# A change to a kernel

A Trainium2 kernel in raw Bass. Each change is traced through the code before it is run; then its result is given, and at the end why.

## The inputs

From the reference program:

~~~python
kernel_name = 'mk_prb_d2_jaxref_r8_318fe0'
~~~

The reference program's inputs, by name, type and shape:

~~~text
L0_attn_x: float32 [8, 256, 128]
L0_attn_gamma: float32 [1, 1, 128]
L0_attn_beta: float32 [1, 1, 128]
L0_attn_w_qkv: float32 [128, 384]
L0_attn_w_out: float32 [128, 128]
L0_attn_b_out: float32 [128]
L0_ffn_norm_scale: float32 [128]
L0_ffn_w_router: float32 [8, 128]
L0_ffn_w_up: float32 [8, 512, 128]
L0_ffn_w_down: float32 [8, 128, 256]
L1_attn_gamma: float32 [128]
L1_attn_w_q: float32 [128, 1024]
L1_attn_w_kv: float32 [128, 2048]
L1_attn_null_kv: float32 [16, 4, 64]
L1_attn_q_scale: float32 [64]
L1_attn_k_scale: float32 [64]
L1_attn_w_out: float32 [1024, 128]
L1_ffn_gate_w: float32 [8, 128]
L1_ffn_w13_weight: float32 [8, 512, 128]
L1_ffn_w2_weight: float32 [8, 128, 256]
~~~

## The kernel

This version passes the check below. Parts that the changes do not touch are left out, as marked.

~~~python
from contextlib import ExitStack
import numpy as np
import concourse.bass as bass
from concourse import mybir
F32 = mybir.dt.float32
F32R = mybir.dt.float32r
F16 = mybir.dt.float16
U32 = mybir.dt.uint32
ALU = mybir.AluOpType
ACT = mybir.ActivationFunctionType
AX = mybir.AxisListType
P = 128
B, S, D = 8, 256, 128
T = S // P
TILES = B * T
E = 8
# ... lines 17 to 19 left out
H1, DH1 = 16, 64
HD1 = H1 * DH1
HP = H1 // 2
# ... lines 23 to 27 left out
HALF = 8
STEPS = T * HP
NS = B * STEPS
NULL_PARTS = (0, 32, 64)
NULL_ROWS = 96
FAR = 1e38
FMAX = float(np.finfo(np.float32).max)
PAIRS = (2 * TILES + E) // 2
SLOTS = 2 * PAIRS
# ... lines 37 to 43 left out
        self.sem, self.names, self.per = sem, list(names), len(names)
# ... lines 45 to 50 left out
def build(nc, x, w_small, w_up0, w_dn0, w_qk1, w_v1, w_out1, w_up1, w_dn1, null_k, null_v, consts, distance, out):
    ctx = ExitStack()
    with ctx:
        def sb(name, shape, dt=F32):
            return ctx.enter_context(nc.sbuf_tensor(name, shape, dt))
        def sem(name):
            return ctx.enter_context(nc.semaphore(name))
        def progress(name, names):
            return Progress(sem(name), names)
# ... lines 60 to 68 left out
        wout1 = sb("wout1", [P, HP, D])
# ... lines 70 to 78 left out
        ident, ones, head_mask, below, iota_neg, restart, tile_marks, slot_marks, lanes, tokens = (
            cols(cst, CONST, n) for n in ("ident", "ones", "head_mask", "below", "iota_neg", "restart", "tiles", "slots", "lanes", "tokens"))
# ... lines 81 to 96 left out
        lg = sb("lg", [P, TILES, E])
# ... lines 98 to 104 left out
        before = sb("before", [P, 2 * E])
# ... lines 106 to 108 left out
        base = sb("base", [P, E])
        place = sb("place", [P, E, TILES])
# ... lines 111 to 119 stand in the diff
        slot_expert = [sb(f"slot_expert{i}", [1, SLOTS], U32) for i in range(2)]
        rho = sb("rho", [P, 2, TILES])
        share = sb("share", [P, 5, TILES])
# ... lines 123 to 127 left out
        moe_buf = sb("moe_buf", [P, 2560])
        rows_in = [moe_buf[:, i * 256:(i + 1) * 256].rearrange("p (t d) -> p t d", t=2) for i in range(4)]
        rows_out = [moe_buf[:, i * 256:(i + 1) * 256].rearrange("p (t d) -> p t d", t=2) for i in range(4, 6)]
        hidT = [moe_buf[:, i * 512:(i + 1) * 512].rearrange("p (a q) -> p a q", a=4) for i in range(3, 5)]
# ... lines 132 to 134 left out
        tile_in = [moe_buf[:, i * D:(i + 1) * D] for i in range(4)]
# ... lines 136 to 142 left out
        o_half = [qs_all[:, i * 512:(i + 1) * 512] for i in range(2)]
# ... lines 144 to 165 left out
        oT = sb("oT", [P, 4, P])
# ... lines 167 to 175 left out
        def vk_parts(g):
            return vk(g).rearrange("p (a t c) -> p a t c", a=2, t=T)
# ... lines 178 to 185 stand in the diff
        nk_sq = sq[0:NULL * H1, 0:2 * DH1].rearrange("p (a d) -> p a d", a=2)
        def flat(t):
# ... lines 188 to 191 left out
        def raw_up(layer, c):
            if layer == 0:
                return bias[:].rearrange("p h n -> p (h n)")[:, c * QUARTER:(c + 1) * QUARTER]
            return moe_buf[:, c % 2 * QUARTER:(c % 2 + 1) * QUARTER]
# ... lines 196 to 200 left out
        b_prT, b_y = b_rest[:, 0:512], b_rest[:, 512:1024]
        b_pv, b_front = b_last[:, 0:512], b_last[:, 512:1024]
# ... lines 203 to 207 left out
        b_null, b_op = b_sim[0][0:NULL_ROWS, 3 * P:4 * P], b_sim[1][:, 3 * P:4 * P]
# ... lines 209 to 212 left out
        b_hidT, b_rows = b_prT, b_y
# ... lines 214 to 227 left out
        xf_set, keep_set, acc_set = sem("xf_set"), sem("keep_set"), sem("acc_set")
# ... lines 229 to 235 stand in the diff
            sem(n) for n in ("x1_first", "x1_set", "x1_stats", "x1_aggr", "x1_var", "x1_r", "x1_rho", "xn_set"))
        xn_turned, xnT_set, logit1_set = sem("xn_turned"), sem("xnT_set"), sem("logit1_set")
# ... lines 238 to 244 stand in the diff
        mix_dve = {n: sem(f"mixdve_{n}") for n in ("nkmax", "rksum", "qsT", "ctxT", "add")}
# ... lines 246 to 255 left out
        pe_sim, pe_prT, pe_pv, pe_pnT, pe_pvn, pe_oT, pe_op = (
            sem(f"pe_{n}") for n in ("sim", "prT", "pv", "pnT", "pvn", "oT", "op"))
        dve_sim, dve_null, dve_pnh, dve_pnT, dve_rl, dve_norm, dve_oT, dve_add = (
            sem(f"dve_{n}") for n in ("sim", "null", "pnh", "pnT", "rl", "norm", "oT", "add"))
# ... lines 260 to 262 left out
        def unit_vectors(engine, n):
            w, t, g = piece_of(n)
            part = qk[:, w, t, g * 512:g * 512 + 512].rearrange("p (h d) -> p h d", h=HALF)
            norms = rn[:, w, t, g * HALF:(g + 1) * HALF]
            engine.tensor_tensor(part, part, norms.unsqueeze(2).to_broadcast([P, HALF, DH1]), ALU.mult).then_inc(unit, 1)
# ... lines 268 to 273 left out
        def quad_at(s, late):
            m, off = divmod(s - late, 4)
# ... lines 276 to 281 stand in the diff
        T1_AT = STEPS - 11
# ... lines 283 to 289 left out
        def tiles_before(s):
            return sum(at < s for at in TILE_AT)
        def turned_back(s):
            return sum(at <= s for at in BACK_AT)
# ... lines 294 to 296 left out
                    step(s)
# ... lines 298 to 307 stand in the diff
        LOGITS_AT = [2, 6, 13, 15, 23, 24, 25, 26]
# ... lines 309 to 312 left out
        SOURCE0 = 2 * STEPS + 6
        CHUNK = 4
        CHUNKS = 2 * TILES // CHUNK
        def route_at(s):
            return [r for r in range(15) if s == ROUTE0 + 2 * r // 3]
        GROUP_ENDS = (0, 1, 2, 4, B)
# ... lines 319 to 330 stand in the diff
            spare = [*(prb[i][:].rearrange("p a n -> p (a n)") for i in (1, 2)), th[0][:], th[1][:]]
            room = th[q // 2 % 2][:] if layer else spare[q // 2]
            return room[:, q % 2 * LANE_WORDS:(q % 2 + 1) * LANE_WORDS].bitcast(F16).rearrange("p (c r) -> p c r", c=CHUNK)
        def chunks_at(s):
            return [2 * (s - SOURCE0 - 2) + k for k in range(2) if 0 <= s - SOURCE0 - 2 < CHUNKS // 2]
        def half_tiles(h):
            return slice(h * TILES // 2, (h + 1) * TILES // 2)
        block = ctx.enter_context(nc.Block())
        @block.sync
        def _(sp):
# ... lines 341 to 349 left out
            for row in NULL_PARTS:
                sp.dma_start(raw_nv[row:row + NULL * HALF].rearrange("p a d -> p (a d)"), null_v).then_inc(nv_in, 16)
            sp.dma_start(flat(down), w_dn0).then_inc(dn0_in, 16)
            sp.dma_start(wv1[:], w_v1).then_inc(wv_in, 16)
            sp.dma_start(wout1[:].rearrange("p h c -> p (h c)"), w_out1).then_inc(wout_in, 16)
# ... lines 355 to 363 left out
            for i in range(2):
                sp.wait_ge(rows_stored[i], PAIRS_STORED)
# ... lines 366 to 383 left out
        def _(pool):
# ... lines 385 to 393 left out
            def output_bias(at):
# ... lines 395 to 397 left out
                nc.gpsimd.tensor_tensor(acc_all[:, at:at + 4], acc_all[:, at:at + 4], b_out.unsqueeze(1).to_broadcast([P, 4, D]), ALU.add)\
                    .then_inc(bias_added, 1)
            def sorted_tile(layer, i, at, room, sem):
                nc.gpsimd.indirect_dma_start(out=room, out_offset=None, in_=normal_rows[layer],
                                             in_offset=bass.IndirectOffsetOnAxis(ap=source[layer][:, at:at + 1], axis=0)).then_inc(sem, 16)
# ... lines 403 to 409 stand in the diff
            for s in range(PAIRS):
# ... lines 411 to 413 left out
                if s == 9:
                    pool.wait_ge(null_dve, 3)
# ... lines 416 to 422 stand in the diff
            pool.wait_ge(nv_in, 48)
            low = slice(NULL_PARTS[2], NULL_PARTS[2] + NULL * HALF)
            nc.gpsimd.tensor_tensor(nvbd[low], raw_nv[low], nvbd[low].bitcast(F32), ALU.subtract).then_inc(nv_set, 1)
            def take_rows(b):
                if b == 0:
                    pool.wait_ge(nv_set, 1)
                    for i in range(2):
                        pool.wait_ge(rows_stored[i], PAIRS_STORED)
# ... lines 431 to 437 left out
            def row_roots(g):
                tiles = group_tiles(g)
                pool.wait_ge(x1_var, 2 * g + 2)
                nc.gpsimd.tensor_tensor(rowr[:, 0:2, tiles], rowvar[:, 0:2, tiles],
                                        halves[:, 0:1].unsqueeze(2).to_broadcast([P, 2, tiles.stop - tiles.start]), ALU.pow).then_inc(x1_r, 1)
# ... lines 443 to 477 left out
                    x1_normal(s - 18)
# ... lines 479 to 487 stand in the diff
                    for i in range(4):
                        sorted_tile(1, i, i, tile_in[i % 4], rows_loaded[i % 4])
                for i in tile_at(s, 1):
                    if i + 4 < TILES1:
                        pool.wait_ge(tile_pe["turn"], i + 1)
                        sorted_tile(1, i + 4, i + 4, tile_in[i % 4], rows_loaded[i % 4])
            def take_tiles(s):
                p = s - TAKE_TILES
                if p == 0:
                    for i in range(2):
                        pool.wait_ge(rows_stored[i], PAIRS_STORED + 16 * ((TILES1 + 1 - i) // 2))
# ... lines 499 to 509 left out
        def _(act):
# ... lines 511 to 514 left out
            def turned(g):
                act.wait_ge(z_turned, g + 1)
                nc.scalar.activation(zT[:, g], turn_ring[g % 4][:, 0:S], ACT.Copy).then_inc(zT_set, 1)
# ... lines 518 to 521 left out
            def split_up(layer, c):
                act.wait_ge(up1_in[c] if layer else up0_in, 16)
                if layer:
                    nc.scalar.activation(quarter(up_h, c), raw_up(1, c), ACT.Copy).then_inc(up_hi[1], 1)
                else:
# ... lines 527 to 533 stand in the diff
            row_sds(1)
            for c in range(2):
# ... lines 536 to 542 left out
            act.wait_ge(*ROUTED("gap"))
            nc.scalar.activation(share[:, 1], share[:, 0], ACT.Exp).then_inc(gap_exp, 1)
# ... lines 545 to 548 left out
            def biases(heads):
                act.wait_ge(dist_in, 16)
                act.wait_ge(up_lo[0], 4)
                for h in heads:
                    nc.scalar.activation(bias[:, h], dist, ACT.Copy, scale=slopes()[h]).then_inc(bias_set, 1)
            def mixing(tick):
                for g in batch_in(tick - 1):
# ... lines 556 to 558 left out
                    nc.scalar.activation(vk(g), mix_bank[g], ACT.Copy).then_inc(mix_act["vk"], 1)
                for g in batch_in(tick - 3):
# ... lines 561 to 563 left out
                    nc.scalar.activation(mix[g % 2][:], mix_bank[g][:, P:P + D], ACT.Copy).then_inc(mix_act["mix"], 1)
# ... lines 565 to 572 left out
            def split_qk(n):
                act.wait_ge(wqk_in, 16)
                c = slice(n * HD1, (n + 1) * HD1)
                nc.scalar.activation(wqk_h[:, c], raw_qk[:, c], ACT.Copy).then_inc(wqk_hi, 1)
            def null_values():
                act.wait_ge(nv_in, 48)
                act.wait_ge(nv_zero, 1)
                for row in NULL_PARTS:
                    rows = slice(row, row + NULL * HALF)
                    nc.scalar.activation(nvbd[rows], raw_nv[rows], ACT.Copy).then_inc(nv_high, 1)
            def pair_input(s):
# ... lines 584 to 586 left out
                nc.scalar.activation(pair_h[s % 2][:], pair_T[s % 2][:, 0:2 * P], ACT.Copy).then_inc(pair_act["xh"], 1)
# ... lines 588 to 592 left out
            def pair_hidden(s):
# ... lines 594 to 596 left out
                nc.scalar.activation(hidT[s % 2].rearrange("p a q -> p (a q)"), b_hidT, ACT.Copy).then_inc(pair_act["hidT"], 1)
            def pair_out(s):
# ... lines 599 to 601 left out
                nc.scalar.activation(rows_out[s % 2].rearrange("p t d -> p (t d)"), b_rows[:, 0:2 * D], ACT.Copy).then_inc(pair_act["out"], 1)
# ... lines 603 to 626 left out
            def attention_rows(s):
                for b in batch_at(s, T1_AT):
# ... lines 629 to 631 left out
                    nc.scalar.activation(xaT[b % 2][:], b_T1, ACT.Copy, scale=gamma1).then_inc(act_xaT, 1)
# ... lines 633 to 635 left out
                    nc.scalar.activation(xa_h[:], xaT[b % 2][:], ACT.Copy).then_inc(act_xa_h, 1)
            def front(s):
                for m in piece_at(s, PROJ_AT):
# ... lines 639 to 643 left out
                    nc.scalar.activation(part, b_front, ACT.Copy).then_inc(act_proj, 1)
# ... lines 645 to 660 left out
                for m in quad_at(s, V_AT):
# ... lines 662 to 666 left out
                    nc.scalar.activation(v[:, t, g * 512:g * 512 + 512], b_y, ACT.Copy, scale=rho[:, 0, T * b + t:T * b + t + 1]).then_inc(act_v, 1)
            def tile_parts(s):
# ... lines 669 to 673 left out
                for i in done:
                    act.wait_ge(tile_pe["down"], i + 1)
                    if i >= 2:
                        act.wait_ge(rows_stored[i % 2], PAIRS_STORED + 16 * (i // 2))
                if hidden or done:
                    slot = hidden[0] % 2 if hidden else (done[0] + 1) % 2
                    part = slice(0 if hidden else HID, HID + D if done else HID)
                    nc.scalar.activation(tile_back[slot][:, part], b_up[:, part], ACT.Copy).then_inc(tile_act["back"], 1)
# ... lines 682 to 686 left out
                for i in tile_at(s, 1):
# ... lines 688 to 690 left out
                    nc.scalar.activation(xf_h[:, i % 2 * P:(i % 2 + 1) * P], b_tile, ACT.Copy).then_inc(tile_act["xh"], 1)
            def router_inputs(s):
                for b in [b for b in range(B) if s == LOGITS_AT[b]]:
# ... lines 694 to 696 left out
                    nc.scalar.activation(th[b % 2][:, 0:S], b_up[:, 0:S], ACT.Copy).then_inc(xnT_set, 1)
# ... lines 698 to 712 left out
            def values(s):
                for k in step_at(s, 1):
# ... lines 715 to 718 left out
                    nc.scalar.activation(prT[k % 3][:, :, 0:n], b_prT[:, 0:2 * n].rearrange("p (a n) -> p a n", a=2),
                                         ACT.Copy).then_inc(act_prT, 1)
            all_steps(tile_parts, scores, router_inputs, route1, front, values, attention_rows, late_mixing)
        @block.vector
        def _(dve):
# ... lines 724 to 781 left out
            def best_of(layer, tag, src, val, hit, n=E):
# ... lines 783 to 785 left out
                nc.vector.tensor_tensor(hit[:], src[:], along(val, n), ALU.is_equal).then_inc(*f(f"hit{tag}"))
                dve.wait_ge(*ROUTED(f"hit{tag}", layer))
                nc.vector.tensor_tensor(hit[:], hit[:], over_tiles(iota_neg[:, 0:n], n), ALU.mult).then_inc(*f(f"named{tag}"))
            def first_of(layer, tag, hit, name, pick, n=E):
# ... lines 790 to 793 left out
                nc.vector.tensor_tensor(pick[:], over_tiles(iota_neg[:, 0:n], n), along(name, n), ALU.is_equal).then_inc(*f(f"pick{tag}"))
                dve.wait_ge(*ROUTED(f"pick{tag}", layer))
            def without(layer, tag, dst, pick, src):
                nc.vector.scalar_tensor_tensor(out=dst[:], in0=pick[:], scalar=-FMAX, in1=src[:], op0=ALU.mult, op1=ALU.add)\
                    .then_inc(*routes[layer](tag))
# ... lines 799 to 804 left out
            def bases(layer):
                f = routes[layer]
                dve.wait_ge((counted, counted1)[layer], 1)
                nc.vector.tensor_copy(before[:], (b_count, b_gate)[layer][:, COUNT0[layer]:COUNT0[layer] + 2 * E]).then_inc(*f("before"))
                dve.wait_ge(*ROUTED("before", layer))
                nc.vector.tensor_tensor(fill[:], before[:, E:2 * E].unsqueeze(2).to_broadcast([P, E, TILES]),
                                        tile_marks.unsqueeze(1).to_broadcast([P, E, TILES]), ALU.is_gt).then_inc(*f("fill"))
# ... lines 812 to 818 left out
                nc.vector.scalar_tensor_tensor(out=base[:], in0=base[:], scalar=float(P), in1=before[:, 0:E], op0=ALU.mult, op1=ALU.add)\
                    .then_inc(*f("first"))
            def places(layer):
                f = routes[layer]
                dve.wait_ge(*ROUTED("first", layer))
                nc.vector.tensor_tensor(rank[:], rank[:], base[:].unsqueeze(2).to_broadcast([P, E, TILES]), ALU.add).then_inc(*f("place"))
# ... lines 825 to 832 left out
            def where(layer):
                f = routes[layer]
                flat_pos = pos[layer][:].rearrange("p k i -> p (k i)")
                dve.wait_ge(*ROUTED("pos", layer))
# ... lines 837 to 858 stand in the diff
                else:
                    dve.wait_ge(lanes_read, CHUNKS)
                nc.vector.tensor_copy(source[layer][:], b_source[layer]).then_inc(*routes[layer]("source"))
            def slots(layer):
                f = routes[layer]
                nc.vector.tensor_tensor(past[:], upto[0:1].unsqueeze(1).to_broadcast([1, SLOTS, E]),
                                        slot_marks[0:1].unsqueeze(2).to_broadcast([1, SLOTS, E]), ALU.is_le).then_inc(*f("past"))
                dve.wait_ge(*ROUTED("past", layer))
                nc.vector.tensor_reduce(slotf[:], past[:], AX.X, ALU.add).then_inc(*f("slotf"))
                dve.wait_ge(*ROUTED("slotf", layer))
                nc.vector.tensor_scalar(slot_expert[layer][:], slotf[:], float(E - 1), None, ALU.min).then_inc(*f("slots"))
# ... lines 870 to 873 left out
            nc.vector.tensor_tensor(lg[:], b_logit[:, 0:TILES * E].rearrange("p (i e) -> p i e", e=E), along(ratio[:], E), ALU.mult)\
                .then_inc(*routes[0]("lg"))
            dve.wait_ge(*ROUTED("lg"))
            best_of(0, 0, lg, best[:, 0], hit)
            first_of(0, 0, hit, which[:, 0], pick[0])
            without(0, "rest", lg2, pick[0], lg)
            best_of(0, 1, lg2, best[:, 1], hit)
            first_of(0, 1, hit, which[:, 1], pick[1])
            nc.vector.tensor_tensor(share[:, 0], best[:, 1], best[:, 0], ALU.subtract).then_inc(*routes[0]("gap"))
            ranks(0)
# ... lines 884 to 896 stand in the diff
                dve.wait_ge(*ROUTED("den"))
                nc.vector.reciprocal(share[:, 3], share[:, 2]).then_inc(*routes[0]("w0"))
                dve.wait_ge(*ROUTED("w0"))
                nc.vector.tensor_tensor(share[:, 4], share[:, 3], share[:, 1], ALU.mult).then_inc(*routes[0]("w1"))
                dve.wait_ge(*ROUTED("w1"))
                nc.vector.tensor_scalar(half_share[0][:], share[:, 3:5], 0.5, None, ALU.mult).then_inc(*routes[0]("share"))
# ... lines 903 to 1036 left out
            def route1_part(p):
                f = routes[1]
                if p == 0:
                    dve.wait_ge(logit1_set, B)
                    nc.vector.tensor_copy(lg[:], b_gate[:, 0:TILES * E].rearrange("p (i e) -> p i e", e=E)).then_inc(*f("lg"))
                    dve.wait_ge(*ROUTED("lg", 1))
                    nc.vector.tensor_reduce(best[:, 0], lg[:], AX.X, ALU.max).then_inc(*f("top"))
                    dve.wait_ge(*ROUTED("top", 1))
                    nc.vector.tensor_tensor(lg2[:], lg[:], along(best[:, 0], E), ALU.subtract).then_inc(*f("shift"))
                if p == 2:
                    dve.wait_ge(shift_exp, 1)
                    nc.vector.tensor_reduce(best[:, 0], lg2[:], AX.X, ALU.add).then_inc(*f("sum"))
                    dve.wait_ge(*ROUTED("sum", 1))
                    nc.vector.reciprocal(best[:, 1], best[:, 0]).then_inc(*f("rsum"))
                    dve.wait_ge(*ROUTED("rsum", 1))
                    nc.vector.tensor_tensor(lg[:], lg2[:], along(best[:, 1], E), ALU.mult).then_inc(*f("prob"))
                if p == 3:
                    dve.wait_ge(*ROUTED("prob", 1))
                    nc.vector.tensor_reduce(grp[:], lg[:].rearrange("p i (g e) -> p i g e", g=GROUPS), AX.X, ALU.max).then_inc(*f("grp"))
# ... lines 1056 to 1085 left out
                if p == 15:
                    nc.vector.tensor_tensor(share[:, 0], best[:, 0], best[:, 1], ALU.add).then_inc(*f("den"))
                    dve.wait_ge(*ROUTED("den", 1))
                    nc.vector.reciprocal(share[:, 1], share[:, 0]).then_inc(*f("rden"))
                    dve.wait_ge(*ROUTED("rden", 1))
                    for k in range(2):
                        ins = nc.vector.scalar_tensor_tensor(out=half_share[1][:, k], in0=best[:, k], scalar=0.5, in1=share[:, 1],
                                                             op0=ALU.mult, op1=ALU.mult)
                    ins.then_inc(*f("share"))
            def route1(s):
                for r in route_at(s):
# ... lines 1097 to 1106 stand in the diff
                    nc.vector.tensor_copy(lanes_room, b_lanes).then_inc(lanes_copied, 1)
                if s == SOURCE0 + 7:
                    sources(1)
                    route1_part(15)
            def front(s):
# ... lines 1112 to 1116 left out
                for m in piece_at(s, SUM_AT):
# ... lines 1118 to 1120 left out
                    part = ss[:, w, t, g * HALF:(g + 1) * HALF]
                    nc.vector.tensor_reduce(part, sq[:].rearrange("p (h d) -> p h d", h=HALF), AX.X, ALU.add).then_inc(dve_ss, 1)
# ... lines 1123 to 1139 left out
            def last_rows(s):
                p = s - TAKE_TILES - 2
                if p % 2 == 0 and 0 <= p < 2 * B:
                    b = p // 2
                    mine = acc_all[:, T * b:T * b + T]
                    dve.wait_ge(rows_taken[b % 2], ROWS_TAKEN + 16 * 2 * T * (b // 2 + 1))
                    done = sum(4 * m + 10 <= s for m in range(4 * b + 4))
# ... lines 1147 to 1154 left out
            def scores(s):
                for m in quad_at(s, 7):
                    tile, first = m // 2 % T, m % 2 * HALF
                    dve.wait_ge(act_exp, 8 * m + 8)
                    heads8 = rl[:, tile, first:first + HALF]
                    nc.vector.reciprocal(heads8, lsum[:, tile, first:first + HALF]).then_inc(dve_rl, 1)
                    dve.wait_ge(dve_rl, m + 1)
# ... lines 1162 to 1169 stand in the diff
                    if k == 0:
                        dve.wait_ge(bias_set, H1)
# ... lines 1172 to 1179 left out
                for m in quad_at(s, 5):
                    dve.wait_ge(pe_pnT, m + 1)
                    if m:
                        dve.wait_ge(pe_pvn, m)
                    nc.vector.tensor_copy(pnT[:], b_null).then_inc(dve_pnh, 1)
# ... lines 1185 to 1191 stand in the diff
                        dve.wait_ge(dve_add, m)
                    if m % 4 == 0 and b < 2:
                        dve.wait_ge(xn_set, b + 1)
                    ended = sum(TAKE_TILES + 2 + 2 * k < s for k in range(b + 1))
# ... lines 1196 to 1198 left out
                    nc.vector.tensor_tensor(acc_all[:, i], b_op, acc_all[:, i], ALU.add).then_inc(dve_add, 1)
                for k in step_at(s, 1):
# ... lines 1201 to 1205 left out
                        dve.wait_ge(nv_zero, 3)
                    copies = pn3[m % 2][:].rearrange("p (g c) -> p g c", c=32)[:, :, at:at + 2 * NULL]
# ... lines 1208 to 1218 stand in the diff
            for i in range(2):
                ch = slice(i * DH1, (i + 1) * DH1)
# ... lines 1221 to 1223 left out
        def _(pe):
# ... lines 1225 to 1249 left out
            def mixing(tick):
                for g in batch_in(tick):
                    pe.wait_ge(xaT_set, g + 1)
                    if g < 2:
                        pe.wait_ge(pair_dve["hid"], PAIRS - 1)
                    elif g < 5:
                        pe.wait_ge(pair_dve["hid"], PAIRS)
                    elif g == 5:
                        pe.wait_ge(pair_act["out"], PAIRS)
# ... lines 1259 to 1277 left out
                for g in batch_in(tick - 1):
# ... lines 1279 to 1283 left out
                    for t in range(T):
                        ins = nc.tensor.transpose(bk[:, S + t * P:S + (t + 1) * P], keT(g)[:, t * P:(t + 1) * P], ident)
# ... lines 1286 to 1293 stand in the diff
                    ins = nc.tensor.matmul(b_lanes if layer else b_source[0], number if layer else hot, hot if layer else number,
                                           start=(k == 0), stop=(k == 2 * TILES - 1), skip_group_check=True)
                ins.then_inc(lanes_read, 1)
            def turn_sources():
                pe.wait_ge(lanes_copied, 1)
                nc.tensor.transpose(b_source[1], lanes_room, ident[0:SLOTS, 0:SLOTS]).then_inc(lanes_turned, 1)
# ... lines 1300 to 1304 left out
            pe.wait_ge(*ROUTED("before"))
# ... lines 1306 to 1321 stand in the diff
                    pe.wait_ge(pair_dve["hid"], s - 1)
                for t, e in enumerate(pair_experts[s]):
                    tok = slice(t * P, (t + 1) * P)
# ... lines 1325 to 1329 left out
            def pair_hidden(s):
# ... lines 1331 to 1337 stand in the diff
                ins.then_inc(pair_pe["hidT"], 1)
            def pair_down(s):
# ... lines 1340 to 1342 left out
                for t, e in enumerate(pair_experts.pop(s)):
                    for a in range(HB):
                        ins = nc.tensor.matmul(b_rows[:, t * D:(t + 1) * D], hidT[s % 2][:, t * HB + a],
                                               down[:, bass.ds(e, 1), a * D:(a + 1) * D].rearrange("p e n -> p (e n)"),
                                               start=(a == 0), stop=(a == HB - 1), skip_group_check=True)
                ins.then_inc(pair_pe["down"], 1)
            pe.wait_ge(*ROUTED("source"))
            load_experts(0)
            pe.wait_ge(up_lo[0], 4)
            pe.wait_ge(dn0_in, 16)
            for s in range(2):
                pair_turn(s)
            for s in range(PAIRS + 2):
                if s < PAIRS:
                    pair_ups(s)
                if s + 2 < PAIRS:
# ... lines 1359 to 1361 left out
                if 1 <= s <= PAIRS:
                    pair_hidden(s - 1)
                if s >= PAIRS:
                    mixing(s - PAIRS)
            pe.wait_ge(null_dve, 4)
            nc.tensor.transpose(b_prT[:, 0:NULL * H1], nkw[:].rearrange("p a d -> p (a d)"), ident[0:NULL * H1, 0:NULL * H1])\
# ... lines 1368 to 1378 left out
            def front(s):
                for m in piece_at(s, PROJ_AT):
# ... lines 1381 to 1390 left out
                    project_qk(b_front, t, w * HD1 + g * 512).then_inc(pe_proj, 1)
# ... lines 1392 to 1439 left out
            def tile_parts(s):
# ... lines 1441 to 1457 left out
                for i in tile_at(s, 1):
# ... lines 1459 to 1464 left out
                    mine = slice(i % 2 * P, (i % 2 + 1) * P)
# ... lines 1466 to 1468 left out
                for i in tile_at(s, 0):
                    if i == 0:
                        pe.wait_ge(*ROUTED("source", 1))
# ... lines 1472 to 1478 stand in the diff
            def scores(s):
                for m in quad_at(s, 5):
                    pe.wait_ge(dve_null, 4 * m + 4)
                    pe.wait_ge(dve_sim, min(2 * s - 1, 2 * NS - 1))
                    nc.tensor.transpose(b_null, pn3[m % 2][:], ident).then_inc(pe_pnT, 1)
# ... lines 1484 to 1497 stand in the diff
                        qt, hp = divmod(k % STEPS, HP)
                        ch, n, toks = slice(i * DH1, (i + 1) * DH1), NULL + P * (qt + 1), slice(qt * P, (qt + 1) * P)
# ... lines 1500 to 1503 left out
                        for m in quad_at(k - 1, 10) if i else quad_at(k - 1, 5):
                            pe.wait_ge(dve_add if i else dve_pnT, m + 1)
                        nc.tensor.matmul(b_sim[i][:, 0:n], qT[ch, hp, toks], kT[ch, hp, 0:n], start=True, stop=True).then_inc(pe_sim, 1)
            def values(s):
                for k in step_at(s, 3):
                    b, p = divmod(k, STEPS)
                    if k % 4 == 0:
                        if k:
                            pe.wait_ge(dve_norm, k // 4)
                        pe.wait_ge(act_v, 4 * b + p // 4 + 1)
                    pe.wait_ge(act_prT, k + 1)
                    for i in range(2):
                        h = 2 * (p % HP) + i
                        at = (k % 4 * 2 + i) * DH1
                        for c in range(p // HP + 1):
                            ins = nc.tensor.matmul(b_pv[:, at:at + DH1], prT[k % 3][:, i, c * P:(c + 1) * P], v[:, c, h * DH1:(h + 1) * DH1],
                                                   start=(k % 4 == 0 and i == 0 and c == 0), stop=False, skip_group_check=True)
                    ins.then_inc(pe_pv, 1)
                for m in quad_at(s, 6):
                    if m == 0:
                        pe.wait_ge(nv_set, 1)
                        pe.wait_ge(nv_high, 3)
# ... lines 1526 to 1541 stand in the diff
                        pe.wait_ge(act_v, m)
                    else:
                        pe.wait_ge(wv_in, 16)
                    if m >= 2:
                        pe.wait_ge(dve_oT, m - 1)
# ... lines 1547 to 1549 left out
                    project_v(b_y, b, n // 2, n % 2 * 512).then_inc(pe_v, 1)
# ... lines 1551 to 1639 left out
~~~

## The check

Each version is built for the chip and then run in the instruction-level simulator with its race detector on. The run must end, and the outputs must be finite and agree with the reference within bounds. A version can fail by a data race, a semaphore race, a deadlock, NaN or inf, wrong values, a read of memory that it has not written, or a refusal by the build. The simulator fills memory that was never written with NaN and refuses most reads of bytes that still belong to an earlier tile. The race detector takes semaphore waits and drains, with what follows from them, as order. Queue order serves between TensorE's matmuls and transposes, except in the row-tile case below; on another engine it does not order a compute instruction's write after an earlier compute instruction's read, whatever the distance. It also counts as data races, when nothing orders them, two engines on one PSUM bank and 32-partition quadrant, reads included; two matmuls from different row tiles of one tiling mode into one bank and quadrant; and two Pool instructions in which different Q7 cores both read or both write the same 16 partitions, the cores being counted from each operand's start partition. A wait on an engine's compute instruction covers its earlier compute instructions. Most reads of SBUF or PSUM bytes last written under another tensor's name are refused, padding included.

## Change 1, to the kernel above

~~~diff
--- before.py
+++ after.py
@@ -111,9 +111,8 @@
         posf = sb("posf", [P, 2, TILES])
         pos = [sb(f"pos{i}", [P, 2, TILES], U32) for i in range(2)]
         where_u = sb("where_u", [P, 2, 2 * TILES], U32)
-        where_n = sb("where_n", [P, 2, 2 * TILES], F16)
+        where_f = sb("where_f", [P, 2, 2 * TILES])
         lanes_n = sb("lanes_n", [P, P], F16)
-        tokens_n = sb("tokens_n", [P, 2 * TILES], F16)
         source = [sb(f"source{i}", [P, SLOTS], U32) for i in range(2)]
         past = sb("past", [1, SLOTS, E])
         slotf = sb("slotf", [1, SLOTS])
@@ -178,8 +177,7 @@
         zT = qkT[:, 0:B * S].rearrange("p (b n) -> p b n", b=B)
         def xaT_of(g):
             return qkT[:, (B + g) * S:(B + g + 1) * S] if g < 2 else prT_all[:, (g - 2) * S:(g - 1) * S]
-        named, numbered = (moe_buf[:, i * TILES * SLOTS:(i + 1) * TILES * SLOTS].bitcast(F16).rearrange("p (c t) -> p c t", t=SLOTS)
-                           for i in range(2))
+        numbered = moe_buf[:, 0:TILES * SLOTS].bitcast(F16).rearrange("p (c t) -> p c t", t=SLOTS)
         raw_qk = v[:].rearrange("p t n -> p (t n)")
         dist = prb[0][:, 0]
         lanes_room = fill[0:SLOTS].rearrange("p e i -> p (e i)")
@@ -229,7 +227,7 @@
         counted, gap_exp = sem("counted"), sem("gap_exp")
         counted1, shift_exp = sem("counted1"), sem("shift_exp")
         kept = [sem(f"kept{i}") for i in range(2)]
-        lane_hit, lanes_read, named_set, numbers_set = sem("lane_hit"), sem("lanes_read"), sem("named_set"), sem("numbers_set")
+        lane_hit, lanes_read, numbers_set = sem("lane_hit"), sem("lanes_read"), sem("numbers_set")
         lanes_copied, lanes_turned = sem("lanes_copied"), sem("lanes_turned")
         bias_added = sem("bias_added")
         x1_first, x1_set, x1_stats, x1_aggr, x1_var, x1_r, x1_rho, xn_set = (
@@ -238,7 +236,7 @@
         rows_loaded = [sem(f"rows_loaded{i}") for i in range(4)]
         rows_stored = [sem(f"rows_stored{i}") for i in range(2)]
         rows_taken = [sem(f"rows_taken{i}") for i in range(2)]
-        PAIRS_LOADED, PAIRS_STORED, ROWS_TAKEN = 32 * PAIRS // 4, 16 * PAIRS // 2, 16 * 2 * T * B // 2
+        PAIRS_STORED, ROWS_TAKEN = 16 * PAIRS // 2, 16 * 2 * T * B // 2
         end_first, end_set, out_stored = sem("end_first"), sem("end_set"), sem("out_stored")
         mix_pe = {n: sem(f"mixpe_{n}") for n in ("qk", "vk", "ctx", "mix", "out")}
         mix_act = {n: sem(f"mixact_{n}") for n in ("kexp", "vk", "mix")}
@@ -276,6 +274,15 @@
             return [m] if not off and 0 <= m < 4 * B else []
         def batch_in(g):
             return [g] if 0 <= g < B else []
+        LAST = 4 * B - 1
+        def outputs_at(s):
+            return [m for m in quad_at(s, 8) if m != LAST - 1] + [m for m in quad_at(s, 7) if m == LAST - 1]
+        def projected_at(s):
+            return [m for m in quad_at(s, 10) if m != LAST - 1] + [m for m in quad_at(s, 11) if m == LAST - 1]
+        def turned_bank(a, m):
+            return b_y if m < LAST else (b_front if a else b_y)[:, 0:2 * P]
+        def parts_out(m):
+            return [(0, 2), (2, 4)] if m == LAST else [(0, 4)]
         def step_at(s, late):
             return [s - late] if 0 <= s - late < NS else []
         PROJ_AT, SUM_AT, ROOT_AT, UNIT_AT, TURN_AT, V_AT = -9, -8, -7, -6, -4, 2
@@ -298,10 +305,11 @@
         ON_DVE = (0, B - 1)
         FIRST = lambda n: [f"max{n}", f"hit{n}", f"named{n}", f"least{n}", f"pick{n}"]
         PLACES = ["both", "rank", "before", "fill", "ntile", "upto", "base", "first", "place", "own0", "own1", "posf0", "posf1", "pos",
-                  "lane", "tile", "where", "marked", "past", "slotf", "slots", "source"]
-        routes = [progress("route0", ["lg", *FIRST(0), "rest", *FIRST(1), "gap", *PLACES, "den", "w0", "w1", "share"]),
+                  "lane", "tile", "where"]
+        SLOTTED = ["past", "slotf", "slots"]
+        routes = [progress("route0", ["lg", *FIRST(0), "rest", *FIRST(1), "gap", *PLACES, "source", *SLOTTED, "den", "w0", "w1", "share"]),
                   progress("route1", ["lg", "top", "shift", "sum", "rsum", "prob", "grp", *FIRST("g0"), "grest", *FIRST("g1"), "gmask", "masked",
-                                      *FIRST(0), "rest", *FIRST(1), *PLACES, "den", "rden", "share"])]
+                                      *FIRST(0), "rest", *FIRST(1), *PLACES, *SLOTTED, "source", "den", "rden", "share"])]
         def ROUTED(name, layer=0):
             return routes[layer].sem, routes[layer].index[name]
         COUNT0 = (0, TILES * E)
@@ -319,12 +327,13 @@
         def group_tiles(g):
             return slice(T * GROUP_ENDS[g], T * GROUP_ENDS[g + 1])
         pair_h, pair_l = (xa_h, xf_h), (xa_l, xf_l)
+        def parts_of(s):
+            return range(2 if s < PAIRS - 1 else 1)
+        PAIRS_LOADED = [sum(16 * len(parts_of(s)) for s in range(i, PAIRS, 4)) for i in range(4)]
         def pair_th(s):
             return th[s % 2][:].rearrange("p (t n) -> p t n", t=2)
         def pair_half(s, which):
             return pair_up[s % 2][:].rearrange("p (t n) -> p t n", t=2)[:, :, which * HID:(which + 1) * HID]
-        def token_names():
-            return tokens_n[:].unsqueeze(2).to_broadcast([P, 2 * TILES, SLOTS])
         LANE_RING = (8, 4)
         LANE_WORDS = CHUNK * P // 2
         def lane_room(layer, q):
@@ -403,7 +412,7 @@
             def pair_rows(s):
                 if s >= 4:
                     pool.wait_ge(pair_pe["turn"], s - 3)
-                for t in range(2):
+                for t in parts_of(s):
                     sorted_tile(0, s, 2 * s + t, rows_in[s % 4][:, t], rows_loaded[s % 4])
             pool.wait_ge(kept[0], 32)
             pool.wait_ge(*ROUTED("source"))
@@ -416,7 +425,7 @@
                     pool.wait_ge(half_set, 1)
                     nc.gpsimd.tensor_tensor(nk_ss[:, 2:4], nk_ss[:, 0:2], halves[0:NULL * H1, 0:2], ALU.pow).then_inc(null_pool, 1)
             for i in range(4):
-                pool.wait_ge(rows_loaded[i], PAIRS_LOADED)
+                pool.wait_ge(rows_loaded[i], PAIRS_LOADED[i])
             pool.wait_ge(bias_added, 4)
             pool.wait_ge(null_pool, 1)
             pool.wait_ge(nv_high, 3)
@@ -479,9 +488,6 @@
             def tile_rows(s):
                 if s - 1 in SPLIT_AT:
                     split_up(SPLIT_AT.index(s - 1))
-                if s == SOURCE0 + 1:
-                    pool.wait_ge(*ROUTED("marked", 1))
-                    nc.gpsimd.tensor_tensor(numbered, named, token_names(), ALU.mult).then_inc(named_set, 1)
                 if s == SOURCE0 + 8:
                     pool.wait_ge(kept[1], 16 * B)
                     pool.wait_ge(*ROUTED("source", 1))
@@ -527,7 +533,6 @@
                     nc.scalar.activation(quarter(up_h, c), raw_up(0, c), ACT.Copy, scale=rms_scale).then_inc(up_hi[0], 1)
             act.wait_ge(const_in, 16)
             nc.scalar.activation(lanes_n[:], lanes, ACT.Copy).then_inc(numbers_set, 1)
-            nc.scalar.activation(tokens_n[:], tokens, ACT.Copy).then_inc(numbers_set, 1)
             row_sds(0)
             for g in range(B // 2):
                 turned(g)
@@ -837,22 +842,20 @@
                 nc.vector.tensor_scalar(where_u[:, 0], flat_pos, P - 1, None, ALU.bitwise_and).then_inc(*f("lane"))
                 nc.vector.tensor_scalar(where_u[:, 1], flat_pos, 7, None, ALU.logical_shift_right).then_inc(*f("tile"))
                 dve.wait_ge(*ROUTED("tile", layer))
-                nc.vector.tensor_copy(where_n[:], where_u[:]).then_inc(*f("where"))
-            def mark_tiles(layer):
+                nc.vector.tensor_copy(where_f[:], where_u[:]).then_inc(*f("where"))
+            def list_chunk(layer, q):
                 dve.wait_ge(*ROUTED("where", layer))
                 if layer:
                     dve.wait_ge(up_lo[1], 4)
                 else:
-                    dve.wait_ge(numbers_set, 2)
-                nc.vector.tensor_tensor(named, lanes_n[:, 0:SLOTS].unsqueeze(1).to_broadcast([P, 2 * TILES, SLOTS]),
-                                        where_n[:, 1].unsqueeze(2).to_broadcast([P, 2 * TILES, SLOTS]), ALU.is_equal).then_inc(*routes[layer]("marked"))
-            def lane_chunk(layer, q):
-                dve.wait_ge(*ROUTED("where", layer))
+                    dve.wait_ge(numbers_set, 1)
                 if q >= LANE_RING[layer]:
                     dve.wait_ge(lanes_read, layer * CHUNKS + q - LANE_RING[layer] + 1)
-                nc.vector.tensor_tensor(lane_room(layer, q), lanes_n[:].unsqueeze(1).to_broadcast([P, CHUNK, P]),
-                                        where_n[:, 0, CHUNK * q:CHUNK * q + CHUNK].unsqueeze(2).to_broadcast([P, CHUNK, P]), ALU.is_equal)\
-                    .then_inc(lane_hit, 1)
+                for c in range(CHUNK):
+                    k = CHUNK * q + c
+                    nc.vector.tensor_scalar(numbered[:, k], lanes_n[:, 0:SLOTS], where_f[:, 1, k:k + 1], tokens[:, k:k + 1], ALU.is_equal, ALU.mult)
+                    ins = nc.vector.tensor_scalar(lane_room(layer, q)[:, c], lanes_n[:], where_f[:, 0, k:k + 1], None, ALU.is_equal)
+                ins.then_inc(lane_hit, 1)
             def sources(layer):
                 if layer:
                     dve.wait_ge(lanes_turned, 1)
@@ -884,13 +887,10 @@
             bases(0)
             places(0)
             where(0)
-            mark_tiles(0)
-            dve.wait_ge(*ROUTED("marked"))
-            nc.vector.tensor_tensor(numbered, named, token_names(), ALU.mult).then_inc(named_set, 1)
             for q in range(CHUNKS):
-                lane_chunk(0, q)
+                list_chunk(0, q)
+            sources(0)
             slots(0)
-            sources(0)
             def shares():
                 dve.wait_ge(gap_exp, 1)
                 nc.vector.tensor_scalar(share[:, 2], share[:, 1], 1.0, None, ALU.add).then_inc(*routes[0]("den"))
@@ -1097,10 +1097,8 @@
                     route1_part(r)
                 if s == SOURCE0:
                     where(1)
-                if s == SOURCE0 + 1:
-                    mark_tiles(1)
                 for q in chunks_at(s):
-                    lane_chunk(1, q)
+                    list_chunk(1, q)
                 if s == SOURCE0 + 6:
                     slots(1)
                     dve.wait_ge(lanes_read, 2 * CHUNKS)
@@ -1162,8 +1160,11 @@
                     dve.wait_ge(pe_pvn, m + 1)
                     if m >= 2:
                         dve.wait_ge(pe_oT, m - 1)
-                    nc.vector.tensor_tensor(o_half[m % 2].rearrange("p (h d) -> p h d", h=HALF), b_pv.rearrange("p (h d) -> p h d", h=HALF),
-                                            heads8.unsqueeze(2).to_broadcast([P, HALF, DH1]), ALU.mult).then_inc(dve_norm, 1)
+                    for a, e in parts_out(m):
+                        cols_of, heads = slice(a * P, e * P), slice(2 * a, 2 * e)
+                        nc.vector.tensor_tensor(o_half[m % 2][:, cols_of].rearrange("p (h d) -> p h d", d=DH1),
+                                                b_pv[:, cols_of].rearrange("p (h d) -> p h d", d=DH1),
+                                                heads8[:, heads].unsqueeze(2).to_broadcast([P, 2 * (e - a), DH1]), ALU.mult).then_inc(dve_norm, 1)
                 for k in step_at(s, 0):
                     qt, hp = divmod(k % STEPS, HP)
                     n = NULL + P * (qt + 1)
@@ -1185,7 +1186,7 @@
                     dve.wait_ge(dve_pnh, m + 1)
                     low = slice(NULL_PARTS[1], NULL_PARTS[1] + 2 * HALF)
                     nc.vector.tensor_tensor(pnT[low], b_null[low], pnT[low].bitcast(F32), ALU.subtract).then_inc(dve_pnT, 1)
-                for m in quad_at(s, 10):
+                for m in projected_at(s):
                     b = m // 4
                     dve.wait_ge(pe_op, m + 1)
                     if m:
@@ -1208,11 +1209,12 @@
                     nc.vector.tensor_copy(copies.rearrange("p g (i c) -> p g i c", c=NULL),
                                           prb[k % 3][:, :, 0:NULL].unsqueeze(1).to_broadcast([P, 3, 2, NULL])).then_inc(dve_null, 1)
             def turned_outputs(s):
-                for m in quad_at(s, 8):
-                    dve.wait_ge(pe_oT, m + 1)
+                for m in outputs_at(s):
                     if m:
                         dve.wait_ge(pe_op, m)
-                    nc.vector.tensor_copy(oT[:].rearrange("p a q -> p (a q)"), b_y).then_inc(dve_oT, 1)
+                    for i, (a, e) in enumerate(parts_out(m)):
+                        dve.wait_ge(pe_oT, m + 1 + i)
+                        nc.vector.tensor_copy(oT[:, a:e].rearrange("p a q -> p (a q)"), turned_bank(a, m)).then_inc(dve_oT, 1)
             dve.wait_ge(null_pe, 1)
             dve.wait_ge(mix_pe["vk"], 2)
             turned = b_prT[:, 0:NULL * H1].rearrange("p (h i j) -> p h i j", i=2, j=NULL)
@@ -1286,8 +1288,6 @@
                     ins.then_inc(mix_pe["vk"], 1)
             def sources(layer, q):
                 pe.wait_ge(lane_hit, layer * CHUNKS + q + 1)
-                if q == 0:
-                    pe.wait_ge(named_set, layer + 1)
                 for c in range(CHUNK):
                     k = CHUNK * q + c
                     hot, number = lane_room(layer, q)[:, c], numbered[:, k]
@@ -1306,16 +1306,16 @@
             for q in range(CHUNKS):
                 sources(0, q)
             def pair_turn(s):
-                pe.wait_ge(rows_loaded[s % 4], 32 * (s // 4 + 1))
+                pe.wait_ge(rows_loaded[s % 4], sum(16 * len(parts_of(i)) for i in range(s % 4, s + 1, 4)))
                 if s >= 2:
                     pe.wait_ge(pair_dve["xl"], s - 1)
-                for t in range(2):
+                for t in parts_of(s):
                     ins = nc.tensor.transpose(pair_T[s % 2][:, t * P:(t + 1) * P], rows_in[s % 4][:, t], ident)
                 ins.then_inc(pair_pe["turn"], 1)
             pair_experts = {}
             def load_experts(s):
                 if s < PAIRS:
-                    pair_experts[s] = [pe.value_load(slot_expert[0][0:1, 2 * s + t:2 * s + t + 1], min_val=0, max_val=E - 1) for t in range(2)]
+                    pair_experts[s] = [pe.value_load(slot_expert[0][0:1, 2 * s + t:2 * s + t + 1], min_val=0, max_val=E - 1) for t in parts_of(s)]
             def pair_ups(s):
                 pe.wait_ge(pair_dve["xl"], s + 1)
                 if s >= 2:
@@ -1331,7 +1331,7 @@
                 pe.wait_ge(pair_dve["hid"], s + 1)
                 if s >= 1:
                     pe.wait_ge(pair_act["hidT"], s)
-                for t in range(2):
+                for t in parts_of(s):
                     for a in range(HB):
                         ins = nc.tensor.transpose(b_hidT[:, (t * HB + a) * P:(t * HB + a + 1) * P],
                                                   th[s % 2][:, t * HID + a * P:t * HID + (a + 1) * P], ident)
@@ -1472,7 +1472,7 @@
                         load_expert(0)
                     else:
                         pe.wait_ge(tile_dve["xl"], i)
-                    pe.wait_ge(rows_loaded[i % 4], PAIRS_LOADED + 16 * (i // 4 + 1))
+                    pe.wait_ge(rows_loaded[i % 4], PAIRS_LOADED[i % 4] + 16 * (i // 4 + 1))
                     pe.wait_ge(dve_oT, s // 4 - 1)
                     pe.wait_ge(act_v, min((s - V_AT) // 4 + 1, 4 * B))
                     nc.tensor.transpose(b_tile, tile_in[i % 4], ident).then_inc(tile_pe["turn"], 1)
@@ -1484,14 +1484,15 @@
                 if s == 0:
                     pe.wait_ge(null_dve, 6)
                     pe.wait_ge(mix_dve["add"], B)
-                for m in quad_at(s, 10):
+                for m in projected_at(s):
                     pe.wait_ge(wout_in, 16)
-                    pe.wait_ge(dve_oT, m + 1)
                     pe.wait_ge(dve_sim, min(2 * s, 2 * NS))
                     if m:
                         pe.wait_ge(dve_add, m)
-                    for a in range(4):
-                        ins = nc.tensor.matmul(b_op, oT[:, a], wout1[:, m % 2 * 4 + a], start=(a == 0), stop=(a == 3))
+                    for i, (first, end) in enumerate(parts_out(m)):
+                        pe.wait_ge(dve_oT, m + 1 + i)
+                        for a in range(first, end):
+                            ins = nc.tensor.matmul(b_op, oT[:, a], wout1[:, m % 2 * 4 + a], start=(a == 0), stop=(a == 3))
                     ins.then_inc(pe_op, 1)
                 for i in range(2):
                     for k in step_at(s, 0):
@@ -1526,16 +1527,17 @@
                     pe.wait_ge(dve_pnT, m + 1)
                     nc.tensor.matmul(b_pv, pnT[:], nvbd[:, m % 2], start=False, stop=True, skip_group_check=True).then_inc(pe_pvn, 1)
             def shared_bank(s):
-                for m in quad_at(s, 8):
-                    pe.wait_ge(dve_norm, m + 1)
+                for m in outputs_at(s):
                     pe.wait_ge(act_v, min(m + 2, 4 * B))
                     if m:
                         pe.wait_ge(dve_oT, m)
                     if tiles_before(s):
                         pe.wait_ge(tile_dve["xl"], tiles_before(s))
-                    for i in range(4):
-                        ins = nc.tensor.transpose(b_y[:, i * P:(i + 1) * P], o_half[m % 2][:, i * P:(i + 1) * P], ident)
-                    ins.then_inc(pe_oT, 1)
+                    for i, (a, e) in enumerate(parts_out(m)):
+                        pe.wait_ge(dve_norm, m + 1 + i)
+                        for c in range(a, e):
+                            ins = nc.tensor.transpose(turned_bank(a, m)[:, (c - a) * P:(c - a + 1) * P], o_half[m % 2][:, c * P:(c + 1) * P], ident)
+                        ins.then_inc(pe_oT, 1)
                 for m in quad_at(s, V_AT):
                     b, n = divmod(m, 4)
                     if m:
~~~

### Trace

1. The hunks in order.
 - `where_n`, `tokens_n` (F16) go; `where_f` [P,2,32] F32 comes.
 - `named` goes; `numbered` moves to `moe_buf` words 0..639.
 - `named_set` goes; `PAIRS_LOADED` becomes a list of four.
 - New helpers: `LAST`, `outputs_at`, `projected_at`, `turned_bank`, `parts_out`, `parts_of`.
 - Progress names: "marked" goes; "source" stands before `SLOTTED` in route 0, after it in route 1.
 - Pool: `pair_rows` gathers one half for the last pair; the named-by-tokens product goes.
 - ACT: one `numbers_set` increment instead of two.
 - DVE: `list_chunk` replaces `mark_tiles` and `lane_chunk`; layer 0 now runs `sources(0)` before `slots(0)`.
 - DVE and PE: quad 31 is normalized, turned and copied in two parts; quad 30 is turned at lateness 7 and projected at 11.
 - PE: the `named_set` wait goes; the pair loops use `parts_of`; the `rows_loaded` counts follow.

2. Sizes. TILES = 16, PAIRS = (32+8)//2 = 20, SLOTS = 40. `numbered` holds 16*40 = 640 words, or 1280 F16 = 32 rows of 40. k runs 0..31 (q = 0..7, c = 0..3), so `numbered[:, k]` is [P,40] and stays inside. The view fits.

3. Are the operands of the new `tensor_scalar` legal? `where_f[:, 1, k:k+1]` and `tokens[:, k:k+1]` are both [P,1] F32. The Trainium skill's Vector page asks that two pointer scalars share a dtype, and they do. Lane numbers up to 127 and tile numbers up to 39 are exact. `tokens` is fp32 from `cst`; ACT waits `const_in` before `numbers_set`, and DVE waits `numbers_set` 1, which one remaining increment reaches.

4. Is the removed `named_set` order replaced? Per chunk DVE writes `numbered[:, k]` and the lane room alternately, and the last write increments `lane_hit`. PE waits `lane_hit >= layer*8+q+1`, and that covers the earlier DVE writes. For q = 0, 3, 7 in layer 0 the waits are 1, 4, 8; in layer 1 they are 9, 12, 16. Closed.

5. Reuse. Does `where(1)` overwrite `where_f` while chunk 7 of layer 0 still reads? `sources(0)` waits `lanes_read, CHUNKS`, and PE gave that after `lane_hit` 8, so those reads are finished. Layer 1 `numbered` lies where `raw_up(1, c)` was; the wait `up_lo[1], 4` is retained. `tile_in` gathers over it only after `ROUTED("source", 1)`, itself after `lanes_turned`. Layer 0 gathers `rows_in` over `numbered` after `ROUTED("source")`, given after `lanes_read` 8. These hold.

6. Half of the last pair. `parts_of(19)` = range(1). `PAIRS_LOADED[i]`: i = 0,1,2 have five pairs, 160 each; i = 3 holds pairs 3,7,11,15,19 = 4*32+16 = 144. `pair_turn(19)` waits 144, and `pair_turn(4)` waits 64. Tile waits add 16 from those bases. For slot 39: 32 assignments of 128 rows over 8 experts need at most 32+7 = 39 tiles, so it is never a destination. `pair_out` for s = 19 copies 2*D columns of `b_rows`, its second half being pair 18's finite values. What the stores do with it is in lines left out; if it is scattered as tile 39, no token position points there.

7. Progress order. DVE layer 0: `where`, then `sources(0)` gives "source", then `slots(0)` gives "past", "slotf", "slots", then "den". The list has the same order. Layer 1: `slots(1)` at SOURCE0+6, `sources(1)` at SOURCE0+7; also the same. The indices agree with the increments.

8. Who relied on the old order? In layer 0, a wait on "source" formerly covered "slots", since slots came first. Users of `slot_expert[0]`: PE, in `load_experts`:
 `pe.value_load(slot_expert[0][0:1, 2 * s + t:2 * s + t + 1], ...)`.
 Its call stands directly under a wait:
 `pe.wait_ge(*ROUTED("source"))` / `load_experts(0)` / `pe.wait_ge(up_lo[0], 4)`.
 These lines are printed consecutively, and no hunk touches them.

9. Could something else order this read? The write is `nc.vector.tensor_scalar(slot_expert[layer][:], slotf[:], ...).then_inc(*f("slots"))`, which is three semaphore values after "source". PE's last waits ahead of that one are "before" and `lane_hit` up to 8, all on DVE work before "source". A hidden wait on "slots" ahead of `sources(0, q)` would block, because "source" itself needs `lanes_read` 8 from PE. The wait directly ahead of the load reaches only "source". So the load of slots 0 and 1 is unordered against the write of `slot_expert[0]`.

10. Timing. After "source", DVE still has `past` (320 elements), a reduction over 320 and a 40-element clamp, the last two each behind a wait. PE loads as soon as "source" arrives, so it reads `slot_expert[0]` before its only writer. The value read is the fill, then the DVE write lands on bytes with an unordered read. The first use of the wrong expert, `pair_ups(0)`, comes after gathers of around 2 µs, later than that write. Layer 1 is not hit: its "source" still follows "slots".

11. The tail split. m = 31: norm parts give `dve_norm` 32, 33; PE waits 32 then 33; `pe_oT` 32, 33; DVE waits 32, 33; `dve_oT` 32, 33; PE waits the same before a = 0,1 and 2,3. start at a = 0 and stop at a = 3 are kept. Part two is turned into `b_front`, whose projections ended long before. m = 30: turned at s = 127, projected at 131; m = 31: turned at 132, projected at 134, so order is kept. `last_rows` still counts `4 * m + 10 <= s`, one step early for m = 30; its use is left out, so it stays open.

12. Weighing. Only step 9 is a fault on every schedule: PE's first `value_load` of `slot_expert[0]` has no order against the DVE write. The forecast is a data race report. The rival is that the load meets unwritten bytes, or a value outside 0..7, and is refused at once. Second to both are wrong experts.

Verdict before the run: it fails with a data race (chance of passing: 4 in 100).

### Result

The version read memory that it had not written, or went out of bounds.

~~~text
RuntimeError: Attempt to read data for sbuf tensor slot_expert0 (id: 57) accessed memory that's uninitialized
~~~

## Trying a fix

Step 9 of the trace already found this fault, and its rival forecast in step 12 is what came out: the message's `slot_expert0` is the tensor whose first `value_load` stands under the wait on "source", three increments before "slots". The repair has to make the tensor engine wait for "slots" of route 0.

~~~diff
--- before.py
+++ after.py
@@ -1347,5 +1347,5 @@
                                                start=(a == 0), stop=(a == HB - 1), skip_group_check=True)
                 ins.then_inc(pair_pe["down"], 1)
-            pe.wait_ge(*ROUTED("source"))
+            pe.wait_ge(*ROUTED("slots"))
             load_experts(0)
             pe.wait_ge(up_lo[0], 4)
~~~

"slots" is incremented by the only write of `slot_expert[0]` and comes after "source", so one wait covers both. `slots(0)` waits only on its own vector results, so no circular wait arises. Layer 1 keeps "slots" before "source". The main remaining risk is a fault hidden until now: the count in `last_rows` still takes quad 30 as projected at step 130, and left-out lines decide whether that matters. Chance of passing: 85 in 100.

The patched version passed the check.

The run confirms that waiting on "slots" ends the unwritten read, and the check found no second fault; the patched version was not run on a chip. The patch cures the fault. The first expert loads now wait for `slots(0)`, which writes what they read, while the Pool gathers still start at "source". Putting `slots(0)` and its names back before `sources(0)` would also serve. No run tested the tail split alone.

## Why change 1 failed

The deciding rule comes from the check: a version can fail by a read of memory that it has not written, and the simulator refuses most such reads, this `value_load` among them. A semaphore wait covers the vector work up to the increment it counts, and nothing after it. Before the change `slots(0)` ran ahead of `sources(0)`, so the wait on "source" covered it. The Trainium skill's architecture page says engines synchronize only through semaphores, so a chip has the same unordered read and can take stale bytes as expert indices.

The trace in hindsight. Steps 8 to 10 reached the cause; step 12 put the wrong failure first. It forecast "a data race report" and left the unwritten read as "the rival". It assumed, without checking, that the race detector would speak first.

Step 10 already held the opposite: PE "reads `slot_expert[0]` before its only writer". The write lies behind `dve.wait_ge(*ROUTED("past", layer))` and `dve.wait_ge(*ROUTED("slotf", layer))`, while PE loads straight after "source". At that load no write has been made yet to pair with the read, and the stated check can fail a version by such a read of memory never written. Step 10 instead let the run go on to the DVE write and to `pair_ups(0)`.

Step 11 says the projections in `b_front` "ended long before" without quoting an order, and it left the count in `last_rows` open. The patched version keeps that tail and passed; this settles the check only.

To carry over. When a producer is moved behind the semaphore step that a consumer waits on, find the last write that step still covers. If the uncovered write is the buffer's first and comes later than the read, expect the simulator to refuse most such reads before it reports any race.
